# A change to a kernel

A Trainium2 kernel in Tile for eight cores. Each change is traced through the code before it is run; then its result is given, and at the end why.

## The inputs

From the reference program:

~~~python
kernel_name = 'mk_conv_seq_d2_conv_nchw256_8c2a18'
~~~

The reference program's inputs, by name, type and shape, before any split over the cores:

~~~text
x: bfloat16 [4, 256, 56, 56]
L0_conv_w1: bfloat16 [128, 256]
L0_conv_b1: bfloat16 [128]
L0_conv_g1: bfloat16 [128]
L0_conv_be1: bfloat16 [128]
L0_conv_w2: bfloat16 [128, 4, 3, 3]
L0_conv_b2: bfloat16 [128]
L0_conv_g2: bfloat16 [128]
L0_conv_be2: bfloat16 [128]
L0_conv_w3: bfloat16 [32, 256, 4]
L0_conv_b3: bfloat16 [32, 256]
L0_conv_g3: bfloat16 [32, 256]
L0_conv_be3: bfloat16 [32, 256]
L0_conv_g4: bfloat16 [256]
L0_conv_be4: bfloat16 [256]
L1_conv_Wq: bfloat16 [256, 256]
L1_conv_Wk: bfloat16 [256, 256]
L1_conv_Wv: bfloat16 [256, 256]
L1_conv_gamma: bfloat16 [1]
~~~

## The kernel

This version passes the check below.

~~~python
import ml_dtypes
import numpy as np
from concourse import bass, mybir
from concourse.libnrt import (
    PhysicalAddress,
    get_dma_mask_from_physical,
    logical_to_physical_core_id,
)
F32 = mybir.dt.float32
BF = mybir.dt.bfloat16
AF = mybir.ActivationFunctionType
OP = mybir.AluOpType
AX = mybir.AxisListType
ET = mybir.EngineType
GROUPS = [list(range(8))]
NPOS = 12544.0
NCH = 4
CW = 392
OWN = 1568
KEYS = 3136
MT = 25
EPS = 1e-5
ACT_PATHS = 18
SHIFT = 5.75
DEN_MIN = 1e-30
DEN_MAX = 1e36
def input_shard_spec():
    return {"x": (("core_a", "core_b"), None, None, None)}
def _consts():
    f = np.zeros((128, 128 + 128 + 32 + 8), np.float32)
    f[:, 0:128] = np.eye(128)
    k = np.arange(128)
    f[:, 128:256] = k[:, None] // 4 == k[None, :] // 4
    f[:, 256:288] = k[:, None] // 4 == np.arange(32)[None, :]
    f[:, 288:296] = (k[:, None] // 4) % 8 == np.arange(8)[None, :]
    e = np.zeros((32, 5, 128), np.float32)
    for h in range(4):
        e[np.arange(32), h, 4 * np.arange(32) + h] = 1.0
    e[:, 4, :] = e[:, 0:4, :].sum(1)
    b = np.zeros((128, 640 + 128), np.float32)
    b[:32, :640] = e.reshape(32, 640)
    b[:, 640:768] = np.eye(128)
    m = np.zeros((2, 128, 2), np.float32)
    m[0, :, 1] = 1.0
    m[1, :, 0] = 1.0
    return f, b.astype(ml_dtypes.bfloat16), m
def _peer_sends(tc, cc, src, dst, sem):
    for arm in tc.SwitchCoreId([ET.Pool], n=128):
        me = arm.pa.phys
        pa = PhysicalAddress.from_phys(me ^ 1)
        cc.remote_dma(
            dst, src, remote_sem=sem, pid=pa.pnc, routing_id=pa.rid,
            dma_engine_mask=get_dma_mask_from_physical(me, me ^ 1),
        )
def kernel(tc, ins, outs):
    nc = tc.nc
    out = outs[0]
    x = ins["x"]
    cf, cb, cm = _consts()
    cf_d = nc.inline_tensor(cf, name="cf32")
    cb_d = nc.inline_tensor(cb, name="cbf16")
    cm_d = nc.inline_tensor(cm, name="cmask")
    half = nc.sync.partition_id() % 2
    with tc.tile_pool(name="main", bufs=1) as P:
        X = P.tile([128, 2, 28, 56], BF, name="X")
        XH = P.tile([128, 2, 2, 56], BF, name="XH")
        w1n = P.tile([128, 256], BF, name="w1n")
        CF = P.tile([128, 296], F32, name="CF")
        CB = P.tile([128, 768], BF, name="CB")
        CM = P.tile([128, 2], F32, name="CM")
        own = x[:, :, bass.ds(half * 28, 28), :].rearrange("o (k p) h w -> p (o k) h w", p=128)
        nc.sync.dma_start(out=w1n[:], in_=ins["L0_conv_w1"][:, :])
        nc.sync.dma_start(out=CB[:], in_=cb_d[:, :])
        nc.sync.dma_start(out=X[:], in_=own)
        for s in range(2):
            row = x[:, :, bass.ds(half * 27 + 28 * s, 1), :].rearrange("o (k p) h w -> p (o k) (h w)", p=128)
            nc.sync.dma_start(out=XH[:, :, s, :], in_=row)
        nc.sync.dma_start(out=CM[:], in_=cm_d[bass.ds(half, 1), :, :].rearrange("o p f -> p (o f)"))
        nc.scalar.dma_start(out=CF[:], in_=cf_d[:, :])
        def vec(name, n, tag):
            t = P.tile([128, n], BF, name=tag + "b")
            nc.scalar.dma_start(out=t[:], in_=ins[name][:].rearrange("(k p) -> p k", p=128))
            f = P.tile([128, n], F32, name=tag)
            nc.vector.tensor_copy(out=f[:], in_=t[:])
            return f
        w2n = P.tile([128, 36], BF, name="w2n")
        nc.scalar.dma_start(out=w2n[:], in_=ins["L0_conv_w2"][:, :, :, :].rearrange("k i a b -> k (i a b)"))
        g1 = vec("L0_conv_g1", 1, "g1")
        be1 = vec("L0_conv_be1", 1, "be1")
        g2 = vec("L0_conv_g2", 1, "g2")
        be2 = vec("L0_conv_be2", 1, "be2")
        w3n = P.tile([32, 256, 4], BF, name="w3n")
        nc.scalar.dma_start(out=w3n[:], in_=ins["L0_conv_w3"][:, :, :])
        g3n = P.tile([32, 2, 256], BF, name="g3n")
        nc.scalar.dma_start(out=g3n[:, 0, :], in_=ins["L0_conv_g3"][:, :])
        nc.scalar.dma_start(out=g3n[:, 1, :], in_=ins["L0_conv_be3"][:, :])
        g4 = vec("L0_conv_g4", 2, "g4")
        be4 = vec("L0_conv_be4", 2, "be4")
        Wn = P.tile([128, 3, 2, 256], BF, name="Wn")
        for i, n in enumerate(("L1_conv_Wq", "L1_conv_Wk", "L1_conv_Wv")):
            nc.scalar.dma_start(out=Wn[:, i], in_=ins[n][:, :].rearrange("(k p) c -> p k c", p=128))
        gam = P.tile([128, 1], BF, name="gam")
        nc.scalar.dma_start(out=gam[:], in_=ins["L1_conv_gamma"][:].unsqueeze(0).broadcast_to([128, 1]))
        gamf = P.tile([128, 1], F32, name="gamf")
        nc.vector.tensor_copy(out=gamf[:], in_=gam[:])
        idf = CF[:, 0:128]
        gsum = CF[:, 128:256]
        mask = CF[:, 256:288]
        mask8 = CF[:, 288:296]
        idb = CB[:, 640:768]
        def sel(h):
            return CB[0:32, h * 128:(h + 1) * 128]
        RC = P.tile([128, NCH, 8, CW], F32, name="RC")
        nc.vector.memset(RC[:], 0.0)
        ones = P.tile([128, 128], BF, name="ones")
        nc.vector.memset(ones[:], 1.0)
        onesf = P.tile([128, 128], F32, name="onesf")
        nc.vector.memset(onesf[:], 1.0)
        eps = P.tile([128, 1], F32, name="eps")
        nc.vector.memset(eps[:], EPS)
        def all_reduce(ps, stat, k, tag):
            tp = ps.tile([128, 512], F32, name="ps")
            nc.tensor.transpose(tp[0:k, 0:128], stat, idf)
            snd = P.tile([k, 128], F32, name="snd" + tag)
            rcv = P.tile([k, 8, 128], F32, name="rcv" + tag)
            nc.vector.tensor_copy(out=snd[:], in_=tp[0:k, 0:128])
            with tc.collective(replica_groups=GROUPS, shared_outs=[rcv[:]], sems=1) as cc:
                inc = cc.remote_dma_broadcast_einops(rcv[:], snd[:], remote_sem=cc.sems[0], repeat="R p f -> S p R f")
                cc.wait_inc(cc.sems[0], inc, acquire=[rcv[:]])
            o = ps.tile([128, 512], F32, name="ps")
            for r in range(8):
                nc.tensor.matmul(o[:, 0:k], lhsT=rcv[:, r, :], rhs=CF[0:k, 0:k], start=(r == 0), stop=(r == 7))
            return o
        def bn_coeffs(ps, mv, g, be, w, tag, stat=None):
            tot = all_reduce(ps, mv, 2 * w, tag)
            t = P.tile([128, w, 2], F32, name="t" + tag)
            nc.vector.tensor_scalar(out=t[:], in0=tot[:, 0:2 * w].rearrange("p (w s) -> p w s", s=2), scalar1=0.125, scalar2=None, op0=OP.mult)
            a = P.tile([128, w], F32, name="a" + tag)
            d = P.tile([128, w], F32, name="d" + tag)
            m, q = t[:, :, 0], t[:, :, 1]
            nc.vector.tensor_tensor(out=a[:], in0=m, in1=m, op=OP.mult)
            nc.vector.tensor_tensor(out=a[:], in0=q, in1=a[:], op=OP.subtract)
            nc.scalar.activation(out=a[:], in_=a[:], func=AF.Sqrt, bias=eps[:], scale=1.0)
            nc.vector.reciprocal(out=a[:], in_=a[:])
            nc.vector.tensor_tensor(out=a[:], in0=a[:], in1=g[:], op=OP.mult)
            nc.vector.tensor_tensor(out=d[:], in0=a[:], in1=m, op=OP.mult)
            nc.vector.tensor_tensor(out=d[:], in0=be[:], in1=d[:], op=OP.subtract)
            return a, d
        def local_stats(parts, tag):
            st = P.tile([128, len(parts), 6], F32, name="st" + tag)
            for i, p in enumerate(parts):
                nc.vector.bn_stats(out=st[:, i, :], in_=p)
            mv = P.tile([128, 2], F32, name="mv" + tag)
            nc.vector.bn_aggr(out=mv[:], in_=st[:])
            nc.vector.scalar_tensor_tensor(out=mv[:, 1:2], in0=mv[:, 0:1], scalar=mv[:, 0:1], in1=mv[:, 1:2], op0=OP.mult, op1=OP.add)
            return mv
        Y1 = P.tile([128, 30, 58], BF, name="Y1")
        nc.gpsimd.memset(Y1[:], 0.0)
        Y2 = P.tile([128, 13, 128], BF, name="Y2")
        Y2f = Y2[:].rearrange("p a b -> p (a b)")
        nc.gpsimd.memset(Y2[:, 12, :], 0.0)
        w1T = P.tile([128, 2, 128], BF, name="w1T")
        BD = P.tile([128, 9, 32, 4], BF, name="BD")
        w2T = P.tile([128, 9, 128], BF, name="w2T")
        W3T = P.tile([128, 256], F32, name="W3T")
        G3b = P.tile([128, 256], F32, name="G3b")
        be3T = P.tile([128, 2, 32], F32, name="be3T")
        mu0 = P.tile([128, 2], F32, name="mu0")
        W3E = P.tile([128, 8, 256], BF, name="W3E")
        dT = P.tile([128, 2, 32], F32, name="dT")
        ndT = P.tile([128, 2, 32], F32, name="ndT")
        cst = P.tile([128, 2], F32, name="cst")
        WvT = P.tile([128, 2, 256], F32, name="WvT")
        BT = P.tile([128, 2, 256], BF, name="BT")
        nS = P.tile([128, 1], F32, name="nS")
        with tc.psum_pool(name="psA", bufs=8) as ps:
            tp = ps.tile([128, 1024], BF, name="ps")
            for k in range(2):
                nc.tensor.transpose(tp[:, k * 128:(k + 1) * 128], w1n[:, k * 128:(k + 1) * 128], idb)
            nc.vector.tensor_copy(out=w1T[:], in_=tp[:, 0:256].rearrange("p (a b) -> p a b", a=2))
            y1 = []
            for t in range(4):
                y = ps.tile([128, 512], F32, name="ps")
                for k in range(2):
                    nc.tensor.matmul(y[:, 0:CW], lhsT=w1T[:, k, :], rhs=X[:, k, 7 * t:7 * t + 7, :].rearrange("p a b -> p (a b)"), start=(k == 0), stop=(k == 1))
                y1.append(y)
            yh = ps.tile([128, 512], F32, name="ps")
            for k in range(2):
                nc.tensor.matmul(yh[:, 0:112], lhsT=w1T[:, k, :], rhs=XH[:, k, :, :].rearrange("p a b -> p (a b)"), start=(k == 0), stop=(k == 1))
            mv1 = local_stats([y[:, 0:CW] for y in y1], "1")
            for t in range(9):
                nc.gpsimd.tensor_tensor(
                    out=BD[:, t], in0=w2n[:].rearrange("p (i t) -> p t i", t=9)[:, t:t + 1, :].broadcast_to([128, 32, 4]),
                    in1=mask.unsqueeze(2).broadcast_to([128, 32, 4]), op=OP.mult)
            a1, d1 = bn_coeffs(ps, mv1[:], g1, be1, 1, "1")
            for t0, n in ((0, 8), (8, 1)):
                tp = ps.tile([128, 1024], BF, name="ps")
                for t in range(n):
                    nc.tensor.transpose(tp[:, t * 128:(t + 1) * 128], BD[:, t0 + t].rearrange("p a b -> p (a b)"), idb)
                nc.vector.tensor_copy(out=w2T[:, t0:t0 + n, :], in_=tp[:, 0:n * 128].rearrange("p (a b) -> p a b", b=128))
            am = P.tile([128, 2], F32, name="am")
            dm = P.tile([128, 2], F32, name="dm")
            nc.vector.tensor_scalar(out=am[:], in0=CM[:], scalar1=a1[:], scalar2=None, op0=OP.mult)
            nc.vector.tensor_scalar(out=dm[:], in0=CM[:], scalar1=d1[:], scalar2=None, op0=OP.mult)
            for s in range(2):
                nc.scalar.activation(out=Y1[:, 29 * s, 1:57], in_=yh[:, 56 * s:56 * s + 56], func=AF.Relu, bias=dm[:, s:s + 1], scale=am[:, s:s + 1])
            for t in range(4):
                nc.scalar.activation(out=Y1[:, 1 + 7 * t:8 + 7 * t, 1:57], in_=y1[t][:, 0:CW].rearrange("p (a b) -> p a b", b=56), func=AF.Relu, bias=d1[:], scale=a1[:])
            zc = []
            for t in range(4):
                z = ps.tile([128, 512], F32, name="ps")
                for tap in range(9):
                    ky, kx = tap // 3, tap % 3
                    nc.tensor.matmul(z[:, 0:CW].rearrange("p (a b) -> p a b", b=56), lhsT=w2T[:, tap, :], rhs=Y1[:, 7 * t + ky:7 * t + ky + 7, kx:kx + 56], start=(tap == 0), stop=(tap == 8))
                zc.append(z)
            mv2 = local_stats([z[:, 0:CW] for z in zc], "2")
            a2, d2 = bn_coeffs(ps, mv2[:], g2, be2, 1, "2")
            for t in range(4):
                nc.scalar.activation(out=Y2f[:, CW * t:CW * t + CW], in_=zc[t][:, 0:CW], func=AF.Relu, bias=d2[:], scale=a2[:])
            w3p = ps.tile([128, 512], F32, name="ps")
            for h in range(4):
                nc.tensor.matmul(w3p[:, 0:256], lhsT=sel(h), rhs=w3n[:, :, h], start=(h == 0), stop=(h == 3))
            nc.tensor.matmul(w3p[:, 256:512], lhsT=sel(4), rhs=g3n[:, 0, :], start=True, stop=True)
            nc.vector.tensor_copy(out=W3T[:], in_=w3p[:, 0:256])
            nc.vector.tensor_copy(out=G3b[:], in_=w3p[:, 256:512])
            tp = ps.tile([128, 1024], BF, name="ps")
            for i in range(2):
                for k in range(2):
                    nc.tensor.transpose(tp[:, (2 * i + k) * 32:(2 * i + k) * 32 + 32], g3n[:, i, k * 128:(k + 1) * 128], idb[0:32, 0:32])
            nc.vector.tensor_copy(out=be3T[:], in_=tp[:, 64:128].rearrange("p (k q) -> p k q", k=2))
            mu = P.tile([128, 2, 32], F32, name="mu")
            nc.scalar.activation(out=mu[:], in_=tp[:, 0:64].rearrange("p (k q) -> p k q", k=2), func=AF.Abs, scale=0.8)
            nc.vector.tensor_tensor(out=mu[:], in0=mu[:], in1=be3T[:], op=OP.add)
            nc.vector.tensor_reduce(out=mu0[:], in_=mu[:], axis=AX.X, op=OP.add)
            tp2 = ps.tile([128, 1024], BF, name="ps")
            for k in range(2):
                for m in range(2):
                    nc.tensor.transpose(tp2[:, m * 256 + k * 128:m * 256 + k * 128 + 128], Wn[:, 2, k, m * 128:(m + 1) * 128], idb)
            nc.vector.tensor_scalar(out=WvT[:], in0=tp2[:, 0:512].rearrange("p (a b) -> p a b", a=2), scalar1=gamf[:], scalar2=None, op0=OP.mult)
            bp = ps.tile([128, 512], F32, name="ps")
            for m in range(2):
                for k in range(2):
                    nc.tensor.matmul(bp[:, m * 256:(m + 1) * 256], lhsT=Wn[:, 0, k, m * 128:(m + 1) * 128], rhs=Wn[:, 1, k, :], start=(k == 0), stop=(k == 1))
            nc.vector.tensor_copy(out=BT[:], in_=bp[:].rearrange("p (a b) -> p a b", a=2))
            SQ = P.tile([128, 2, 256], BF, name="SQ")
            for k in range(2):
                nc.scalar.activation(out=SQ[:, k, :], in_=BT[:, k, :], func=AF.Square, scale=g4[:, k:k + 1])
            sp = ps.tile([128, 512], F32, name="ps")
            for m in range(2):
                for k in range(2):
                    nc.tensor.matmul(sp[:, m:m + 1], lhsT=SQ[:, k, m * 128:(m + 1) * 128], rhs=ones[:, 0:1], start=(k == 0), stop=(k == 1))
            sg = P.tile([128, 2], F32, name="sg")
            nc.vector.tensor_tensor(out=sg[:], in0=g4[:], in1=g4[:], op=OP.mult)
            nc.vector.tensor_tensor(out=sg[:], in0=sg[:], in1=sp[:, 0:2], op=OP.mult)
            sp2 = ps.tile([128, 512], F32, name="ps")
            for k in range(2):
                nc.tensor.matmul(sp2[:, 0:1], lhsT=onesf[:], rhs=sg[:, k:k + 1], start=(k == 0), stop=(k == 1))
            nc.scalar.activation(out=nS[:], in_=sp2[:, 0:1], func=AF.Sqrt, scale=SHIFT * SHIFT)
            nc.vector.tensor_scalar(out=nS[:], in0=nS[:], scalar1=-1.0, scalar2=None, op0=OP.mult)
            YT = P.tile([128, 13, 129], BF, name="YT")
            nc.gpsimd.memset(YT[:], 1.0)
            for t0, n in ((0, 4), (4, 4), (8, 4), (12, 1)):
                tp = ps.tile([128, 1024], BF, name="ps")
                for t in range(n):
                    nc.tensor.transpose(tp[:, t * 128:t * 128 + 128], Y2[:, t0 + t, :], idb)
                nc.vector.tensor_copy(out=YT[:, t0:t0 + n, 0:128], in_=tp[:, 0:128 * n].rearrange("p (a b) -> p a b", b=128))
            gp = ps.tile([128, 512], F32, name="ps")
            for t in range(13):
                nc.tensor.matmul(gp[:, 0:129], lhsT=YT[:, t, 0:128], rhs=YT[:, t, :], start=(t == 0), stop=(t == 12))
            gm = P.tile([128, 32, 4], F32, name="gm")
            g5 = P.tile([128, 5], F32, name="g5")
            nc.vector.tensor_tensor(out=gm[:], in0=gp[:, 0:128].rearrange("p (g j) -> p g j", j=4), in1=mask.unsqueeze(2).broadcast_to([128, 32, 4]), op=OP.mult)
            nc.vector.tensor_reduce(out=g5[:, 0:4], in_=gm[:].rearrange("p g j -> p j g"), axis=AX.X, op=OP.add)
            nc.vector.tensor_copy(out=g5[:, 4:5], in_=gp[:, 128:129])
            tot = all_reduce(ps, g5[:], 5, "3")
            T5 = P.tile([128, 5], F32, name="T5")
            nc.vector.tensor_scalar(out=T5[:], in0=tot[:, 0:5], scalar1=1.0 / NPOS, scalar2=None, op0=OP.mult)
            GB = P.tile([128, 32, 4], F32, name="GB")
            nc.vector.tensor_tensor(out=GB[:], in0=mask.unsqueeze(2).broadcast_to([128, 32, 4]), in1=T5[:, 0:4].unsqueeze(1).broadcast_to([128, 32, 4]), op=OP.mult)
            tw = ps.tile([128, 512], F32, name="ps")
            nc.tensor.matmul(tw[:, 0:256], lhsT=GB[:].rearrange("p g j -> p (g j)"), rhs=W3T[:], start=True, stop=True)
            pm = P.tile([128, 2, 256], F32, name="pm")
            nc.vector.tensor_tensor(out=pm[:, 0, :], in0=tw[:, 0:256], in1=W3T[:], op=OP.mult)
            nc.vector.tensor_scalar(out=pm[:, 1, :], in0=W3T[:], scalar1=T5[:, 4:5], scalar2=None, op0=OP.mult)
            qm = ps.tile([128, 512], F32, name="ps")
            nc.tensor.matmul(qm[:], lhsT=gsum, rhs=pm[:].rearrange("p a b -> p (a b)"), start=True, stop=True)
            A3 = P.tile([128, 256], F32, name="A3")
            nc.scalar.activation(out=A3[:], in_=qm[:, 256:512], func=AF.Square)
            nc.vector.tensor_tensor(out=A3[:], in0=qm[:, 0:256], in1=A3[:], op=OP.subtract)
            nc.scalar.activation(out=A3[:], in_=A3[:], func=AF.Sqrt, bias=eps[:], scale=1.0)
            nc.vector.reciprocal(out=A3[:], in_=A3[:])
            nc.vector.tensor_tensor(out=A3[:], in0=A3[:], in1=G3b[:], op=OP.mult)
            nc.vector.tensor_tensor(out=A3[:], in0=A3[:], in1=W3T[:], op=OP.mult)
            for q in range(8):
                nc.vector.tensor_scalar(out=W3E[:, q, :], in0=A3[:], scalar1=mask8[:, q:q + 1], scalar2=None, op0=OP.mult)
            MD = P.tile([128, 32], F32, name="MD")
            nc.vector.tensor_scalar(out=MD[:], in0=mask, scalar1=T5[:, 4:5], scalar2=None, op0=OP.mult)
            dp = ps.tile([128, 512], F32, name="ps")
            for k in range(2):
                nc.tensor.matmul(dp[:, k * 32:k * 32 + 32], lhsT=A3[:, k * 128:(k + 1) * 128], rhs=MD[:], start=True, stop=True)
            nc.vector.tensor_tensor(out=dT[:], in0=be3T[:], in1=dp[:, 0:64].rearrange("p (k q) -> p k q", k=2), op=OP.subtract)
            nc.vector.tensor_scalar(out=ndT[:], in0=dT[:], scalar1=-1.0, scalar2=None, op0=OP.mult)
        on_act = [(p * ACT_PATHS) // 32 != ((p + 1) * ACT_PATHS) // 32 for p in range(32)]
        nc.vector.tensor_scalar(out=cst[:], in0=mu0[:], scalar1=-0.5, scalar2=None, op0=OP.mult)
        dsel = P.tile([128, 2, 32], F32, name="dsel")
        for p in range(32):
            if on_act[p]:
                nc.gpsimd.memset(dsel[:, :, p:p + 1], 0.0)
            else:
                nc.gpsimd.tensor_copy(out=dsel[:, :, p:p + 1], in_=dT[:, :, p:p + 1])
        dsum = P.tile([128, 2], F32, name="dsum")
        nc.vector.tensor_reduce(out=dsum[:], in_=dsel[:], axis=AX.X, op=OP.add)
        nc.vector.tensor_tensor(out=cst[:], in0=cst[:], in1=dsum[:], op=OP.add)
        V = P.tile([128, 2, OWN], BF, name="V")
        VP = P.tile([128, 2, OWN], BF, name="VP")
        vs = P.tile([128, 2, 2, 2], F32, name="vs")
        with (
            tc.psum_pool(name="psZ", bufs=3) as psz,
            tc.psum_pool(name="psS", bufs=1) as pss,
            tc.sbuf_pool(name="relu", bufs=4) as RP,
            tc.sbuf_pool(name="accp", bufs=2) as AP_,
        ):
            for cc in range(2):
                for hf in range(2):
                    n0 = hf * 784
                    sacc = pss.tile([128, 2, 512], F32, name="sacc")
                    acc = AP_.tile([128, 784], F32, name="acc")
                    xin = X[:, cc, 14 * hf:14 * hf + 14, :].rearrange("p a b -> p (a b)")
                    prev, na = xin, 0
                    for p in range(32):
                        g = 32 * (p // 8)
                        z = psz.tile([128, 2, 512], F32, name="z")
                        for j in range(2):
                            nc.tensor.matmul(z[:, j, 0:CW], lhsT=W3E[g:g + 32, p % 8, cc * 128:(cc + 1) * 128], rhs=Y2f[g:g + 32, n0 + j * CW:n0 + (j + 1) * CW], start=True, stop=True)
                        if on_act[p]:
                            r = RP.tile([128, 2, CW], BF, name="r")
                            nc.scalar.activation(out=r[:], in_=z[:, :, 0:CW], func=AF.Relu, bias=dT[:, cc, p:p + 1], scale=1.0)
                            for j in range(2):
                                nc.tensor.matmul(sacc[:, j, 0:CW], lhsT=idb, rhs=r[:, j, :], start=(na == 0), stop=(na == ACT_PATHS - 1))
                            na += 1
                        else:
                            nc.vector.scalar_tensor_tensor(out=acc[:].rearrange("p (a b) -> p a b", a=2), in0=z[:, :, 0:CW], scalar=ndT[:, cc, p:p + 1], in1=prev.rearrange("p (a b) -> p a b", a=2), op0=OP.max, op1=OP.add)
                            prev = acc[:]
                    vv = V[:, cc, n0:n0 + 784]
                    nc.vector.scalar_tensor_tensor(out=vv.rearrange("p (a b) -> p a b", a=2), in0=sacc[:, :, 0:CW], scalar=cst[:, cc:cc + 1], in1=acc[:].rearrange("p (a b) -> p a b", a=2), op0=OP.add, op1=OP.add, accum_out=vs[:, cc, 0, hf:hf + 1])
                    sq = RP.tile([128, 784], BF, name="sq")
                    nc.scalar.activation(out=sq[:], in_=vv, func=AF.Square, accum_out=vs[:, cc, 1, hf:hf + 1])
        VT = P.tile([128, MT, 256], BF, name="VT")
        VX = P.tile([128, 2, 64], BF, name="VX")
        def key_tile(t, k):
            if t < 12:
                return V[:, k, 128 * t:128 * t + 128]
            if t < 24:
                return VP[:, k, 128 * t - 1504:128 * t - 1376]
            return VX[:, k, :]
        a4 = d4 = None
        with tc.collective(replica_groups=GROUPS, shared_outs=[VP[:]], sems=1, alternate_barrier_sems=True) as cc:
            _peer_sends(tc, cc, V[:], VP[:], cc.sems[0])
            cc.wait_inc(cc.sems[0], 16, acquire=[VP[:]])
        X1 = P.tile([128, 2, OWN], BF, name="X1")
        Gq = P.tile([128, 2, OWN], BF, name="Gq")
        Rs = P.tile([128, 2, OWN], F32, name="Rs")
        Wo = P.tile([128, 2, 256], BF, name="Wo")
        with tc.psum_pool(name="psB", bufs=4) as ps:
            mv4 = P.tile([128, 2, 2], F32, name="mv4")
            nc.vector.tensor_reduce(out=mv4[:], in_=vs[:], axis=AX.X, op=OP.add)
            nc.vector.tensor_scalar(out=mv4[:], in0=mv4[:], scalar1=1.0 / OWN, scalar2=None, op0=OP.mult)
            a4, d4 = bn_coeffs(ps, mv4[:].rearrange("p a b -> p (a b)"), g4, be4, 2, "4")
            for k in range(2):
                nc.vector.tensor_copy(out=VX[:, k, 0:32], in_=V[:, k, OWN - 32:])
                nc.vector.tensor_copy(out=VX[:, k, 32:64], in_=VP[:, k, 0:32])
            for t in range(MT):
                tp = ps.tile([128, 1024], BF, name="tp")
                rows = 64 if t == MT - 1 else 128
                for k in range(2):
                    nc.tensor.transpose(tp[0:rows, k * 128:(k + 1) * 128], key_tile(t, k), idb)
                eng = nc.vector if t % 2 else nc.scalar
                (eng.tensor_copy if t % 2 else eng.copy)(out=VT[0:rows, t, :], in_=tp[0:rows, 0:256])
            for k in range(2):
                nc.vector.tensor_scalar(out=X1[:, k, :], in0=V[:, k, :], scalar1=a4[:, k:k + 1], scalar2=d4[:, k:k + 1], op0=OP.mult, op1=OP.add)
                nc.vector.tensor_scalar(out=Wo[:, k, :], in0=WvT[:, k, :], scalar1=a4[:, k:k + 1], scalar2=None, op0=OP.mult)
            cp = ps.tile([128, 512], F32, name="ps")
            for m in range(2):
                for k in range(2):
                    nc.tensor.matmul(cp[:, m:m + 1], lhsT=WvT[:, k, m * 128:(m + 1) * 128], rhs=d4[:, k:k + 1], start=(k == 0), stop=(k == 1))
            co = P.tile([128, 2], F32, name="co")
            nc.vector.tensor_copy(out=co[:], in_=cp[:, 0:2])
            for j in range(NCH):
                for m in range(2):
                    q = ps.tile([128, 512], F32, name="ps")
                    for k in range(2):
                        nc.tensor.matmul(q[:, 0:CW], lhsT=BT[:, k, m * 128:(m + 1) * 128], rhs=X1[:, k, j * CW:(j + 1) * CW], start=(k == 0), stop=(k == 1))
                    nc.scalar.activation(out=Gq[:, m, j * CW:(j + 1) * CW], in_=q[:, 0:CW], func=AF.Copy, scale=a4[:, m:m + 1])
            for k in range(2):
                nc.vector.tensor_scalar(out=Rs[:, k, :], in0=X1[:, k, :], scalar1=co[:, k:k + 1], scalar2=None, op0=OP.add)
        OT = P.tile([128, NCH, 2, CW], BF, name="OT")
        RCb = RC[:].bitcast(BF)
        DR = P.tile([1, NCH, 2], F32, name="DR")
        def normalize(j, U, da, psm, DN, fast):
            c0 = j * CW
            db = DN.tile([128, 2, CW], BF, name="db")
            nc.vector.tensor_copy(out=db[:], in_=da[:])
            dn = psm.tile([128, 512], F32, name="mm")
            for i in range(2):
                nc.tensor.matmul(dn[:, 0:CW], lhsT=ones[:], rhs=db[:, i, :], start=(i == 0), stop=(i == 1))
            rd = DN.tile([128, CW], F32, name="rd")
            nc.vector.reciprocal(out=rd[:], in_=dn[:, 0:CW])
            un = DN.tile([128, 2, CW], BF, name="un")
            nc.vector.tensor_tensor(out=un[:], in0=U[:, :, 0:CW], in1=rd[:].unsqueeze(1).broadcast_to([128, 2, CW]), op=OP.mult)
            for m in range(2):
                o = psm.tile([128, 512], F32, name="mm")
                for k in range(2):
                    nc.tensor.matmul(o[:, 0:CW], lhsT=Wo[:, k, m * 128:(m + 1) * 128], rhs=un[:, k, :], start=(k == 0), stop=(k == 1))
                nc.vector.tensor_tensor(out=OT[:, j, m, :], in0=o[:, 0:CW], in1=Rs[:, m, c0:c0 + CW], op=OP.add)
            if fast:
                nc.vector.tensor_reduce(out=DR[:, j, 0:1], in_=dn[0:1, 0:CW], axis=AX.X, op=OP.max)
                nc.vector.tensor_reduce(out=DR[:, j, 1:2], in_=dn[0:1, 0:CW], axis=AX.X, op=OP.min)
        def attend(j, pse, psu, psm, PT, DN, NR=None, row1=None):
            c0 = j * CW
            U = psu.tile([128, 2, 512], F32, name="U")
            da = DN.tile([128, 2, CW], F32, name="da")
            for t2 in range(13):
                e = pse.tile([128, 2, 512], F32, name="e")
                pt = PT.tile([128, 2, CW], BF, name="pt")
                ts = [t for t in (2 * t2, 2 * t2 + 1) if t < MT]
                for i, t in enumerate(ts):
                    n_rows = min(128, KEYS - 128 * t)
                    for k in range(2):
                        nc.tensor.matmul(e[0:n_rows, i, 0:CW], lhsT=key_tile(t, k), rhs=Gq[:, k, c0:c0 + CW], start=(k == 0), stop=(k == 1 and NR is None))
                    if NR is not None:
                        nc.tensor.matmul(e[0:n_rows, i, 0:CW], lhsT=row1[:, 0:n_rows], rhs=NR[:], start=False, stop=True)
                w = len(ts)
                rows = min(128, KEYS - 128 * ts[-1])
                if NR is None:
                    nc.scalar.activation(out=pt[0:rows, 0:w, :], in_=e[0:rows, 0:w, 0:CW], func=AF.Exp, bias=nS[0:rows, :])
                else:
                    nc.scalar.activation(out=pt[0:rows, 0:w, :], in_=e[0:rows, 0:w, 0:CW], func=AF.Exp)
                if t2 == 0:
                    nc.vector.tensor_copy(out=da[:], in_=pt[:])
                else:
                    nc.vector.tensor_tensor(out=da[0:rows, 0:w, :], in0=da[0:rows, 0:w, :], in1=pt[0:rows, 0:w, :], op=OP.add)
                for i, t in enumerate(ts):
                    n_rows = min(128, KEYS - 128 * t)
                    for m in range(2):
                        nc.tensor.matmul(U[:, m, 0:CW], lhsT=VT[0:n_rows, t, m * 128:(m + 1) * 128], rhs=pt[0:n_rows, i, :], start=(t == 0), stop=(t == MT - 1))
            return U, da
        def store(j, r):
            b, hh = r // 2, r % 2
            dst = out[b:b + 1, :, 28 * hh + 7 * j:28 * hh + 7 * j + 7, :].rearrange("o (k p) h w -> p (o k) (h w)", p=128)
            nc.sync.dma_start(out=dst, in_=RCb[:, j, r, :].rearrange("p (a b) -> p a b", a=2))
        with (
            tc.psum_pool(name="psE", bufs=2) as pse,
            tc.psum_pool(name="psU", bufs=1) as psu,
            tc.psum_pool(name="psM", bufs=2) as psm,
            tc.sbuf_pool(name="pt", bufs=4) as PT,
            tc.sbuf_pool(name="dn", bufs=2) as DN,
            tc.collective(replica_groups=GROUPS, shared_outs=[RC[:]], sems=NCH, alternate_barrier_sems=True) as cc,
        ):
            for j in range(NCH):
                U, da = attend(j, pse, psu, psm, PT, DN)
                normalize(j, U, da, psm, DN, True)
                for arm in tc.SwitchCoreId([ET.Pool], n=256):
                    r = arm.logical % 8
                    me = int(arm) % 128
                    to = logical_to_physical_core_id(arm.logical - r, arm.node_id_4, trn_type="TRN2")
                    pa = PhysicalAddress.from_phys(to)
                    cc.remote_dma(
                        RCb[:, j, r, :], OT[:, j].rearrange("p a b -> p (a b)"), remote_sem=cc.sems[j],
                        pid=pa.pnc, routing_id=pa.rid, dma_engine_mask=get_dma_mask_from_physical(me, to))
                    if r == 0:
                        cc.wait_inc(cc.sems[j], 4 * 16 + 4 * 8, acquire=[RC[:, j]])
        for j in range(NCH):
            for r in range(8):
                store(j, r)
        fs = P.tile([1, 8], F32, name="fs")
        fr = P.tile([1, 8, 8], F32, name="fr")
        f2 = P.tile([1, 2], F32, name="f2")
        fi = P.tile([1, 1], mybir.dt.int32, name="fi")
        nc.vector.memset(fs[:], 0.0)
        nc.vector.tensor_reduce(out=f2[:, 0:1], in_=DR[:, :, 0], axis=AX.X, op=OP.max)
        nc.vector.tensor_reduce(out=f2[:, 1:2], in_=DR[:, :, 1], axis=AX.X, op=OP.min)
        nc.vector.tensor_scalar(out=fs[:, 0:1], in0=f2[:, 0:1], scalar1=DEN_MAX, scalar2=None, op0=OP.is_gt)
        nc.vector.tensor_scalar(out=fs[:, 1:2], in0=f2[:, 1:2], scalar1=DEN_MIN, scalar2=None, op0=OP.is_lt)
        with tc.collective(replica_groups=GROUPS, shared_outs=[fr[:]], sems=1) as cc:
            inc = cc.remote_dma_broadcast_einops(fr[:], fs[:], remote_sem=cc.sems[0], repeat="R p f -> S p R f")
            cc.wait_inc(cc.sems[0], inc, acquire=[fr[:]])
        fm = P.tile([1, 1], F32, name="fm")
        nc.vector.tensor_reduce(out=fm[:], in_=fr[:], axis=AX.XY, op=OP.max)
        nc.vector.tensor_copy(out=fi[:], in_=fm[:])
        redo = nc.values_load(fi[0:1, 0:1])
        with tc.If(redo != 0):
            row1 = P.tile([128, 128], BF, name="row1")
            nc.vector.memset(row1[:], 0.0)
            nc.vector.memset(row1[0:1, :], 1.0)
            def keys(k, lo, n):
                parts = []
                if lo < OWN:
                    parts.append((V[:, k, lo:min(lo + n, OWN)], 0))
                if lo + n > OWN:
                    s = max(lo, OWN)
                    parts.append((VP[:, k, s - OWN:lo + n - OWN], s - lo))
                return parts
            with (
                tc.psum_pool(name="psE2", bufs=2) as pse,
                tc.psum_pool(name="psU2", bufs=1) as psu,
                tc.psum_pool(name="psM2", bufs=2) as psm,
                tc.sbuf_pool(name="pt2", bufs=2) as PT,
                tc.sbuf_pool(name="dn2", bufs=1) as DN,
                tc.collective(replica_groups=GROUPS, shared_outs=[RC[:]], sems=NCH) as cc,
            ):
                for j in range(NCH):
                    NR = DN.tile([128, CW], BF, name="NR")
                    nc.gpsimd.memset(NR[:], 0.0)
                    for i in range(4):
                        q0 = j * CW + 98 * i
                        mx = DN.tile([98, 8], F32, name="mx")
                        for m in range(7):
                            e = psm.tile([128, 512], F32, name="mm")
                            for ki, part in [(k, pt) for two in zip(keys(0, 448 * m, 448), keys(1, 448 * m, 448)) for k, pt in enumerate(two)]:
                                src, o = part
                                n = src.shape[-1]
                                nc.tensor.matmul(e[0:98, o:o + n], lhsT=Gq[:, ki, q0:q0 + 98], rhs=src, start=(ki == 0), stop=(ki == 1))
                            nc.vector.tensor_reduce(out=mx[:, m:m + 1], in_=e[0:98, 0:448], axis=AX.X, op=OP.max)
                        nc.vector.tensor_reduce(out=mx[:, 7:8], in_=mx[:, 0:7], axis=AX.X, op=OP.max)
                        tp = psm.tile([128, 512], F32, name="mm")
                        nc.tensor.transpose(tp[0:1, 0:98], mx[:, 7:8], idf[0:98, 0:98])
                        nc.vector.tensor_scalar(out=NR[0:1, 98 * i:98 * i + 98], in0=tp[0:1, 0:98], scalar1=-1.0, scalar2=None, op0=OP.mult)
                    U, da = attend(j, pse, psu, psm, PT, DN, NR, row1)
                    normalize(j, U, da, psm, DN, False)
                    inc = cc.remote_dma_broadcast_einops(
                        RCb[:, j], OT[:, j].rearrange("p a b -> p (a b)"), remote_sem=cc.sems[j], repeat="R p f -> S p R f")
                    cc.wait_inc(cc.sems[j], inc, acquire=[RC[:, j]])
            for j in range(NCH):
                for r in range(8):
                    store(j, r)
~~~

## The check

Each version is built for the chip and then run in the instruction-level simulator with its race detector on. The run must end, and the outputs must be finite and agree with the reference within bounds. A version can fail by a data race, a semaphore race, a deadlock, NaN or inf, wrong values, a read of memory that it has not written, or a refusal by the build. The simulator fills memory that was never written with NaN and refuses most reads of bytes that still belong to an earlier tile. Tile gives a tile its slot at its first write; tiles of one tag take their slots in the order in which the code first writes them, while other ready work may be reordered; a deadlock over slots is found when the kernel is built. The race detector takes semaphore waits and drains, with what follows from them, as order. Queue order serves between TensorE's matmuls and transposes, except in the row-tile case below; on another engine it does not order a compute instruction's write after an earlier compute instruction's read, whatever the distance. It also counts as data races, when nothing orders them, two engines on one PSUM bank and 32-partition quadrant, reads included; two matmuls from different row tiles of one tiling mode into one bank and quadrant; and two Pool instructions in which different Q7 cores both read or both write the same 16 partitions, the cores being counted from each operand's start partition. A wait on an engine's compute instruction covers its earlier compute instructions. Most reads of SBUF or PSUM bytes last written under another tensor's name are refused, padding included.

## Change 1, to the kernel above

~~~diff
--- before.py
+++ after.py
@@ -21,7 +21,7 @@
 MT = 25
 EPS = 1e-5
 ACT_PATHS = 18
-SHIFT = 5.75
+SHIFT = 10.5
 DEN_MIN = 1e-30
 DEN_MAX = 1e36
 def input_shard_spec():
@@ -399,7 +399,7 @@
         def normalize(j, U, da, psm, DN, fast):
             c0 = j * CW
             db = DN.tile([128, 2, CW], BF, name="db")
-            nc.vector.tensor_copy(out=db[:], in_=da[:])
+            nc.vector.tensor_scalar(out=db[:], in0=da[:], scalar1=1e-36, scalar2=None, op0=OP.max)
             dn = psm.tile([128, 512], F32, name="mm")
             for i in range(2):
                 nc.tensor.matmul(dn[:, 0:CW], lhsT=ones[:], rhs=db[:, i, :], start=(i == 0), stop=(i == 1))
~~~

### Trace

1. Hunk one alters `SHIFT` from 5.75 to 10.5. It is read only at `nc.scalar.activation(out=nS[:], in_=sp2[:, 0:1], func=AF.Sqrt, scale=SHIFT * SHIFT)`, so `nS`, the bias of the fast `Exp`, grows by 10.5/5.75 = 1.83 times. Hunk two replaces the VectorE copy from `da` (F32) to `db` (BF) with a `tensor_scalar` max against 1e-36. Tags, shapes, slots, semaphores and banks are unchanged.

2. Is the new instruction legal? One SBUF input `[128, 2, CW]`, an fp32 immediate and a bf16 SBUF output are ordinary for `tensor_scalar`; the Trainium skill's VectorE page says an instruction immediate is fp32. 1e-36 is above the smallest normal bf16, about 1.2e-38, so it survives the cast. `da` is fully written at `t2 == 0` by `tensor_copy(out=da[:], in_=pt[:])`, where `w` is 2 and `rows` is 128. Nothing unwritten is read.

3. What does a larger shift do to the numbers? The softmax is invariant to it, because `U` and `da` carry the same factor exp(`nS`), until `pt` underflows. The weights' scale is not printed. If the square root of `sp2` is about 16, the shift moves from 92 to 168; a largest score near 56 then gives exp(-112), which is zero in fp32. If it is about 2, the shift is 21 and nothing underflows. Both cases need tracing.

4. Underflow case, fast path. `da` is 0, `db` becomes 1e-36, and the two matmuls with `ones` give `dn` = 256 * 1e-36 = 2.56e-34. `reciprocal` gives 3.9e33, below 3.4e38. `U` is 0 or tiny, so `un` is finite, and `OT` is finite. A plain copy would have given 1/0 and then 0 * inf; the clamp closes that.

5. Can the clamp hide a bad denominator? The test is `scalar1=DEN_MIN, scalar2=None, op0=OP.is_lt` with 1e-30. 2.56e-34 is below 1e-30, so `fs[:, 1:2]` becomes 1. A row just above 1e-30 is distorted by at most 2.56e-34/1e-30, about 0.03 percent, under bf16 rounding. No row is clamped materially and accepted.

6. Do all cores agree on the branch? `fs` is broadcast into `fr` and `fm` takes the max over `fr`, all eight rows being acquired, so `redo` has the same value everywhere. No core enters the inner collective alone.

7. The redo block may now run. Key chunks: m=0 gives V[0:448]; m=3 starts at 1344, and `keys` gives V[1344:1568] at offset 0 and VP[0:224] at offset 224; m=6 gives VP[1120:1568]. `zip` pairs k=0 with k=1 per part, so each group starts and stops before the next clears bits. Column 448 is the end, and the reduce reads 0:448, all written.

8. `mx` columns 0 to 6 and then 7 are filled for 98 rows before the transpose with `idf[0:98, 0:98]`. `NR` row 0 receives four pieces of 98, which is 392; the other rows are zeroed by the Pool memset. `row1` has ones in row 0 only, so the third matmul adds the negative max to each key row. bf16 rounding of `NR` is common to all keys of a query and cancels.

9. Redo `normalize`: the largest term is near 1, so the sum is near 1 and 1e-36 is nothing. `fast` is False, so `DR` stays. Banks: `e` 2 * 2, `U` 2, `mm` 2, eight in all. `DN` has one slot per tag; `da`, `db`, `rd` and `un` of trip j are used up before trip j+1 needs them, so slots are released forward.

10. Could redo writes to `RC` overtake the fast stores, or `OT` be rewritten under a send? `RC` is named in `shared_outs=[RC[:]]` and the stores read it as the same tile, so its dependencies are tracked; so is `OT` as a DMA source. How the collective's ready signals are emitted is not printed. Each trip waits on its own `cc.sems[j]` with `acquire=[RC[:, j]]`, and the second `store` loop reads after that. Each core broadcasts to its row R, which matches rank r in the fast layout.

11. Without underflow, `redo` is 0, provided `dn` stays above 1e-30 and does not exceed `DEN_MAX`, and the first stores stand with the same ratios as before.

12. No fault was found on either branch. The riskiest new access is the redo rewrite of `RC` after the fast stores, ordered by the tracked `RC` dependency together with `cc.wait_inc(cc.sems[j], inc, acquire=[RC[:, j]])`. The numeric risk of 1/0 is closed by the clamp with the `DEN_MIN` test. The forecast is a pass, with some doubt over a fallback that may not have run before.

Verdict before the run: it passes the check (chance of passing: 80 in 100).

### Result

The version passed the check.

## Why change 1 passed

A near version produced NaN or inf:

~~~text
concourse.bass_interp.WorkerFailure: Worker process crashed during simulation: 1 (exit code 1), 2 (exit code 1), 3 (exit code 1), 4 (exit code 1), 5 (exit code 1), 6 (exit code 1), 7 (exit code 1), 8 (exit code 1)
Worker 1 raised bass_rust.NonfiniteError: rd_1797 has 100352 nonfinite elements, 100%
(The other workers' errors are in this exception's `raised`, and on stderr.)
~~~

From that version to this one:

~~~diff
--- before.py
+++ after.py
@@ -22,5 +22,5 @@
 EPS = 1e-5
 ACT_PATHS = 18
-SHIFT = 40.0
+SHIFT = 10.5
 DEN_MIN = 1e-30
 DEN_MAX = 1e36
@@ -400,5 +400,5 @@
             c0 = j * CW
             db = DN.tile([128, 2, CW], BF, name="db")
-            nc.vector.tensor_copy(out=db[:], in_=da[:])
+            nc.vector.tensor_scalar(out=db[:], in0=da[:], scalar1=1e-36, scalar2=None, op0=OP.max)
             dn = psm.tile([128, 512], F32, name="mm")
             for i in range(2):
~~~

The likeliest place to break was `nc.vector.reciprocal(out=rd[:], in_=dn[:, 0:CW])`. `nS` is minus `SHIFT` times the root of `sp2`. A larger shift can push every `Exp` to zero, which leaves `da` and `dn` at zero and makes the reciprocal nonfinite. The near version has `SHIFT = 40.0` and a plain copy into `db`, and its run stops with `rd_1797` 100% nonfinite. That fits every denominator underflowing. (The printed `rd` tile has 128 * 392 = 50176 elements; the message counts 100352 and does not explain the factor of two.)

Here `scalar1=1e-36, scalar2=None, op0=OP.max` sets a floor of 256 * 1e-36 = 2.56e-34 under `dn`, so `rd` is at most about 3.9e33. The floor lies below `DEN_MIN = 1e-30`, so a fully underflowed query still sets `fs[:, 1:2]`, and the redo path recomputes with a true maximum.

The deciding rule comes from the code: the denominator must not reach the reciprocal as zero, and a clamp on it must, where the underflow test reads the clamped sum as here, stay below the threshold that detects underflow. Both lines differ between the versions, so the two runs do not separate the smaller shift from the clamp. Whether 10.5 underflows any query, and so whether the redo branch was taken, no run shows.

On a chip. No chip run of this version is shown, and a pass in the simulator leaves that open.

The trace in hindsight. The forecast was right, and steps 4 and 5 carry it: the floor keeps the reciprocal finite, and 2.56e-34 stays under 1e-30, so the fallback still fires if a query underflows. The recount agrees: 256 terms, 3.9e33, a distortion of 0.0256 percent, key chunks 1344 to 1792 and 2688 to 3136, and eight PSUM banks. Steps 10 and 12 lean wrongly on `cc.wait_inc`: it executes nothing and makes this core's later accesses to `RC[:, j]` wait for the count, so no trip stops at it. It orders the second stores after the new data, but it cannot hold a peer's rewrite of `RC` behind the fast stores; that rests on the ready signals which step 10 left open. Step 9 is loose: the sum is at least near 1 but can be much larger when many keys score alike, which leaves 1e-36 just as harmless. The score scales in step 3 were guesses, because the inputs' values are not printed; step 10 left the ready signals open. The result shows that the path taken is sound, but not which branch ran, so steps 7 to 10 on the redo remain unproved by it.

To carry over. When a fixed softmax shift grows, check that the denominator cannot reach the reciprocal as zero, and, where the underflow test reads the clamped sum, that any floor put under it, multiplied by the number of summed terms, stays below the threshold that triggers the fallback.
